# A change to a kernel

A Trainium2 kernel in raw Bass. Each change is traced through the code before it is run; then its result is given, and at the end why.

## The inputs

From the reference program:

~~~python
kernel_name = 'mk_adj_preln_d2_adj_512_f18b28'
~~~

The reference program's inputs, by name, type and shape:

~~~text
x: float32 [64, 256, 512]
adj: bool [64, 256, 256]
L0_gnn_Wq: float32 [512, 256]
L0_gnn_Wk: float32 [512, 256]
L0_gnn_Wv: float32 [512, 256]
L0_gnn_Wo: float32 [256, 512]
L0_gnn_bo: float32 [512]
L1_gnn_map_w: float32 [512, 512]
L1_gnn_map_b: float32 [512]
L1_gnn_q_w: float32 [512, 512]
L1_gnn_q_b: float32 [512]
L1_gnn_k_w: float32 [512, 512]
L1_gnn_k_b: float32 [512]
L1_gnn_gcn_map_w: float32 [512, 512]
L1_gnn_gcn_map_b: float32 [512]
L1_gnn_gcn_W: float32 [64, 64]
~~~

## The kernel

This version passes the check below. Parts that the changes do not touch are left out, as marked.

~~~python
from contextlib import ExitStack
import numpy as np
import concourse.bass as bass
from concourse import mybir
F32 = mybir.dt.float32
F32R = mybir.dt.float32r
U8 = mybir.dt.uint8
ALU = mybir.AluOpType
ACT = mybir.ActivationFunctionType
PASSES = ((0, 0), (0, 1), (1, 0))
LN_EPS = 1e-5
COS_EPS = 1e-8
# ... lines 13 to 15 left out
def gnn_two_layers(nc, x, adj, wq, wk, wv, wo, bo, map_t, map_b, q_t, q_b, k_t, k_b, gcn_map, gcn_map_b, gcn_t, out):
    G, N, D = x.shape
    C = N // 128
    KT = D // 128
    DH = 64
    INNER = wq.shape[1]
    H0, H1 = INNER // DH, D // DH
# ... lines 23 to 51 stand in the diff
    with ctx:
        def sb(name, shape, dt=F32):
            return ctx.enter_context(nc.sbuf_tensor(name, shape, dt))
        w_qkv = sb("w_qkv", [128, 2, 3, KT, INNER], F32R)
        w_o = sb("w_o", [128, 2, PAIRS0, D], F32R)
        w_map = sb("w_map", [128, 2, KT, D], F32R)
        w_q = sb("w_q", [128, 2, KT, D], F32R)
        w_k = sb("w_k", [128, 2, KT, D], F32R)
        w_v = sb("w_v", [128, 2, KT, D], F32R)
        bias_o = sb("bias_o", [128, D])
        bias_v = sb("bias_v", [128, D])
        bias_m = sb("bias_m", [128, KT])
        bias_q = sb("bias_q", [128, KT])
# ... lines 65 to 71 stand in the diff
        x_in = sb("x_in", [128, C, D])
        x_mid = sb("x_mid", [128, C, D])
        x_res = sb("x_res", [128, C, D])
        h = sb("h", [128, C, D])
        hT = sb("hT", [128, 2, KT, N], F32R)
        qkm = sb("qkm", [128, 2, KT, N], F32R)
        v0 = sb("v0", [128, C, INNER])
        prob0 = sb("prob0", [128, H0, C, N])
        ptm = sb("ptm", [128, H0, C * N])
        m32 = ptm[:, 0:2, :].rearrange("p a (b n) -> p (a b) n", n=N)
        msq = ptm[:, 2:4, :].rearrange("p a (b n) -> p (a b) n", n=N)
        oT0 = sb("oT0", [128, 2, PAIRS0, N], F32R)
        nrm = sb("nrm", [128, 2, KT, N], F32R)
        q1 = sb("q1", [128, 2, KT, N], F32R)
        k1 = sb("k1", [128, 2, KT, N], F32R)
        v1 = sb("v1", [128, C, D])
# ... lines 88 to 94 stand in the diff
        adj8 = sb("adj8", [128, C, N], U8)
        mask0 = sb("mask0", [128, C, N])
        mask1 = sb("mask1", [128, C, N])
        keep = sb("keep", [128, C, 2])
        stats = sb("stats", [128, C, 6])
        mv = sb("mv", [128, C, 2])
        var_e = sb("var_e", [128, C])
        rstd = sb("rstd", [128, C])
        nmax0 = sb("nmax0", [128, H0, C])
        esum0 = sb("esum0", [128, H0, C])
        rsum0 = sb("rsum0", [128, H0, C])
# ... lines 106 to 117 stand in the diff
            return ctx.enter_context(nc.semaphore(name))
        passed_sync, passed_gpsimd, passed_vector = count("passed_sync"), count("passed_gpsimd"), count("passed_vector")
        stage_in = [count(f"stage_in{k}") for k in range(4)]
        stage_hi = count("stage_hi")
        stage_lo = count("stage_lo")
# ... lines 123 to 126 left out
        fold_full = count("fold_full")
        fold_half = count("fold_half")
        fold_hi = count("fold_hi")
        fold_done = count("fold_done")
        x_loaded = count("x_loaded")
        adj_loaded = count("adj_loaded")
        res_moved = count("res_moved")
        stored = count("stored")
        product_full = count("product_full")
        product_done = count("product_done")
        high_done = count("high_done")
        pT_ready = count("pT_ready")
        stat_done = count("stat_done")
        var_done = count("var_done")
        h_ready = count("h_ready")
        mask0_ready = count("mask0_ready")
        mid_ready = count("mid_ready")
# ... lines 144 to 154 left out
        masked = count("masked")
        exp1_done = count("exp1_done")
        gram_full = count("gram_full")
        gated = count("gated")
# ... lines 159 to 163 left out
        fac_steps = count("fac_steps")
        rel_done = count("rel_done")
        res_added = count("res_added")
        def rounds(eng, body):
            body(None, 0, True)
            with nc.Fori(0, G - 2, engines=[eng.engine], hint_back_edge=True) as a:
# ... lines 170 to 177 stand in the diff
        def halves(w, dst):
            v = w.rearrange("(k p) n -> p k n", p=128)
            return [(v[:, 2 * i:2 * i + 2, :], [dst[:, s, 2 * i:2 * i + 2, :] for s in range(2)]) for i in range(KT // 2)]
        PIECES = [(w.rearrange("(k p) n -> p k n", p=128), [w_qkv[:, s, i, :, :] for s in range(2)])
                  for i, w in enumerate((wq, wk, wv))]
        PIECES += [(wo.rearrange("(k p) n -> p k n", p=128), [w_o[:, s, :, :] for s in range(2)])]
        PIECES += halves(map_t, w_map) + halves(q_t, w_q) + halves(k_t, w_k)
# ... lines 185 to 192 stand in the diff
            with nc.allow_non_contiguous_dma("small biases, once"):
                sp.dma_start(x_in[:, :, :], x[0].rearrange("(c p) d -> p c d", p=128)).then_inc(x_loaded, 16)
                sp.dma_start(adj8[:, :, :], adj[0].rearrange("(c p) j -> p c j", p=128)).then_inc(adj_loaded, 16)
                for k, (src, _) in enumerate(PIECES):
                    if EARLIER[k]:
                        sp.wait_ge(stage_lo, EARLIER[k][-1] + 1)
                        sp.sem_inc(passed_sync, 1)
                    if k == 3:
                        sp.wait_ge(pick_made, 1)
                    dst = slots[SLOT[k]].rearrange("p (a n) -> p a n", n=src.shape[2])
                    sp.dma_start(dst, src).then_inc(stage_in[SLOT[k]], 16)
            def body(a, n, more):
                if more:
                    sp.wait_ge(h_ready, 4 * n + 2)
                    sp.sem_inc(passed_sync, 1)
                    sp.wait_ge(mid_ready, 2 * n + 2)
                    sp.sem_inc(passed_sync, 1)
                    sp.dma_start(x_in[:, :, :], x[n + 1].rearrange("(c p) d -> p c d", p=128)).then_inc(x_loaded, 16)
                if a is not None:
                    sp.wait_ge(res_added, pairs(a, PAIRS1))
                    sp.sem_inc(passed_sync, 1)
                    sp.dma_start(out[a].rearrange("(c p) d -> p c d", p=128), x_res[:, :, :]).then_inc(stored, 16)
                if n is not None:
                    sp.wait_ge(product_done, out_of_psum(n, "wo1"))
                    sp.sem_inc(passed_sync, 1)
                    if a is not None:
                        sp.wait_ge(stored, 16 * a + 16)
                        sp.sem_inc(passed_sync, 1)
                    else:
                        sp.wait_ge(stage_lo, len(PIECES))
                        sp.sem_inc(passed_sync, 1)
                    sp.dma_start(x_res[:, :, :], x_mid[:, :, :]).then_inc(res_moved, 16)
                    if more:
                        sp.wait_ge(keep_ready, n + 1)
                        sp.sem_inc(passed_sync, 1)
                        sp.dma_start(adj8[:, :, :], adj[n + 1].rearrange("(c p) j -> p c j", p=128)).then_inc(adj_loaded, 16)
            rounds(sp, body)
            sp.wait_ge(stored, 16 * G)
            sp.sem_inc(passed_sync, 1)
        @block.gpsimd
        def _(pool):
# ... lines 234 to 236 left out
            g.memset(pick_f[:, :, :], 0.0).then_inc(made, 1)
# ... lines 238 to 245 left out
            for r in range(2):
                pool.wait_ge(made, 7 + r)
                rows = pick_f[32 * r:32 * r + 8, :, :].rearrange("p t (e d) -> p t e d", d=DH)
                g.affine_select(out=rows, in_=rows, compare_op=ALU.not_equal, fill=1.0, base=0,
                                pattern=[[-2, PAIRS1], [-1, 2], [0, DH]], channel_multiplier=1).then_inc(made, 1)
            pool.sem_inc(res_added, PAIRS1)
            pool.sem_inc(nlow_done, 2)
            def rstd_of(k):
                pool.wait_ge(stat_done, 4 * k + 4)
                pool.sem_inc(passed_gpsimd, 1)
                g.tensor_scalar(var_e[:, :], mv[:, :, 1], 1.0, LN_EPS, ALU.mult, ALU.add).then_inc(var_done, 1)
                pool.wait_ge(var_done, 2 * k + 1)
                pool.sem_inc(passed_gpsimd, 1)
                g.tensor_tensor(rstd[:, :], var_e[:, :], minus_half[:, 0:C], ALU.pow).then_inc(var_done, 1)
            pool.wait_ge(made, 9)
            rstd_of(0)
            with nc.allow_non_contiguous_dma("small biases, once"):
                g.dma_start(bias_o[:, :], bo.partition_broadcast(128)).then_inc(small_in, 16)
                for dst, src in ((bias_m, map_b), (bias_q, q_b), (bias_k, k_b)):
                    g.dma_start(dst[:, :], src.rearrange("(k p) -> p k", p=128)).then_inc(small_in, 16)
                for half in range(2):
                    part = slice(64 * half, 64 * half + 64)
                    heads = slice(4 * half, 4 * half + 4)
                    g.dma_start(gcn_rows[part, :, :], gcn_map.rearrange("(h p) d -> p h d", p=DH)[:, heads, :]).then_inc(gcn_in, 16)
# ... lines 270 to 276 stand in the diff
                        pool.sem_inc(passed_gpsimd, 1)
                        if a is not None:
                            pool.wait_ge(product_done, out_of_psum(a, "s3"))
                            pool.sem_inc(passed_gpsimd, 1)
                        g.tensor_scalar(mask0[:, :, :], adj8[:, :, :], FLT_MAX, -FLT_MAX, ALU.mult, ALU.add).then_inc(mask0_ready, 1)
                    elif kind == "mid":
                        if a is None:
                            pool.wait_ge(small_in, 64)
                            pool.wait_ge(stage_lo, 5)
                        else:
                            pool.wait_ge(res_moved, 16 * a + 16)
                            pool.wait_ge(h_ready, 4 * a + 4)
                        pool.wait_ge(x_loaded, 16 * n + 16)
                        for c in range(C):
                            g.tensor_tensor(x_mid[:, c, :], x_in[:, c, :], bias_o[:, :], ALU.add).then_inc(mid_ready, 1)
# ... lines 292 to 295 left out
                    elif kind == "back":
                        pool.wait_ge(rel_done, pairs(a, p) + 1)
                        if p == 0:
                            pool.wait_ge(res_moved, 16 * a + 16)
                        part = x_res[:, :, 128 * p:128 * p + 128]
                        g.tensor_tensor(part, part, rel[:, :, :], ALU.add).then_inc(res_added, 1)
                    elif kind[:3] == "sum":
                        hd = int(kind[3])
                        pool.wait_ge(rsum0_done, H0 * n + hd + 1)
                        pool.sem_inc(passed_gpsimd, 1)
# ... lines 306 to 318 stand in the diff
                            pool.sem_inc(passed_gpsimd, 1)
                        g.tensor_scalar(mask1[:, :, :], adj8[:, :, :], MASKED_L1, 0.0, ALU.mult, ALU.add).then_inc(mask1_ready, 1)
                        for c in range(C):
                            first = adj8[:, c, 0:2]
                            last = g.tensor_scalar(keep[:, c, 0:1], first[:, 0:1], -1.0, 1.0, ALU.mult, ALU.add)
                            last = g.tensor_scalar(keep[:, c, 1:2], first[:, 0:1], -1.0, 1.0, ALU.mult, ALU.add)
# ... lines 325 to 331 stand in the diff
        @block.scalar
        def _(act):
            s_ = nc.scalar
            def split_high(k):
                act.wait_ge(stage_in[SLOT[k]], 16 * len(EARLIER[k]) + 16)
                s_.activation(flat(PIECES[k][1][0]), slots[SLOT[k]], ACT.Copy).then_inc(stage_hi, 1)
            for k in range(4):
                split_high(k)
            act.sem_inc(exp1_done, 4 * PAIRS1)
# ... lines 341 to 353 stand in the diff
                            act.wait_ge(masked, pairs(a, p, 4) + 2 * e + c + 1)
                            e_sl = att[:, p % 2, e, c, :]
                            s_.activation(e_sl, e_sl, ACT.Exp, bias=nmax1[:, p, c, e:e + 1], scale=-1.0,
                                          accum_out=esum1[:, p, c, e:e + 1]).then_inc(exp1_done, 1)
                    elif kind == "turn":
                        for e in range(2):
                            act.wait_ge(t_full, pairs(a, p, 2) + e + 1)
                            act.wait_ge(uv_full, pairs(a, p))
                            s_.activation(uT[:, e, :], t_bank[e][:, :], ACT.Copy).then_inc(uT_ready, 1)
                    elif kind == "value":
                        act.wait_ge(uv_full, pairs(a, p) + 1)
                        act.wait_ge(o_full, pairs(a, p))
                        s_.activation(oT1[:, :], t_bank[0][:, 0:N], ACT.Copy).then_inc(oT1_ready, 1)
                    elif kind[:2] == "ht":
                        t = 2 * "ab".index(kind[3])
                        act.wait_ge(product_full, in_psum(n, kind))
                        s_.activation(flat(hT[:, 0, t:t + 2, :]), bank[bank_of[kind]][:, :], ACT.Relu).then_inc(high_done, 1)
                    elif kind[:2] == "qk":
                        w, t = int(kind[2]) % 2, int(kind[2]) // 2
                        act.wait_ge(product_full, in_psum(n, kind))
                        s_.activation(qkm[:, 0, 2 * w + t, :], bank[bank_of[kind]][:, 0:N], ACT.Copy).then_inc(high_done, 1)
                    elif kind == "av":
                        act.wait_ge(product_full, in_psum(n, kind))
                        s_.activation(flat(oT0[:, 0, :, :]), bank[bank_of[kind]][:, :], ACT.Copy).then_inc(high_done, 1)
                    elif kind in ("exp0", "exp1", "exp2", "exp3"):
                        hd = int(kind[3])
# ... lines 380 to 401 left out
        def _(dve):
            v_ = nc.vector
            dve.sem_inc(product_done, len(BY_VECTOR))
            dve.sem_inc(masked, 4 * PAIRS1)
            dve.sem_inc(gated, 4 * PAIRS1)
            dve.sem_inc(fac_steps, 3 * PAIRS1)
            dve.sem_inc(rel_done, PAIRS1)
            def row_stats(src, c):
                v_.bn_stats(stats[:, c, :], src[:, c, :]).then_inc(stat_done, 1)
            def mean_var(k):
                for c in range(C):
                    dve.wait_ge(stat_done, 4 * k + c + 1)
                    dve.sem_inc(passed_vector, 1)
                    v_.bn_aggr(mv[:, c, :], stats[:, c, :]).then_inc(stat_done, 1)
            def normalise(k, src):
                dve.wait_ge(var_done, 2 * k + 2)
                for c in range(C):
                    v_.tensor_scalar(h[:, c, :], src[:, c, :], mv[:, c, 0:1], rstd[:, c:c + 1], ALU.subtract, ALU.mult).then_inc(h_ready, 1)
            dve.wait_ge(made, 9)
            v_.tensor_copy(pick[:, :, :], pick_f[:, :, :]).then_inc(pick_made, 1)
            dve.wait_ge(x_loaded, 16)
            row_stats(x_in, 0)
            row_stats(x_in, 1)
            mean_var(0)
            normalise(0, x_in)
            def split_low(k):
                high, low = PIECES[k][1]
                dve.wait_ge(stage_hi, k + 1)
                v_.tensor_tensor(flat(low), slots[SLOT[k]], flat(high).bitcast(F32), ALU.subtract).then_inc(stage_lo, 1)
# ... lines 431 to 448 stand in the diff
                        else:
                            dve.wait_ge(fold_full, KT + 1)
                            v_.tensor_copy(bias_v[:, :], bank[0][:, :]).then_inc(fold_done, 1)
                    if kind in BY_VECTOR:
                        full = bank[bank_of[kind]]
                        if kind in ("s0", "s1", "s2", "s3"):
                            if kind == "s0":
                                dve.wait_ge(mask0_ready, n + 1)
                            dve.wait_ge(product_full, in_psum(n, kind))
                            dve.sem_inc(passed_vector, 1)
# ... lines 459 to 465 stand in the diff
                            dve.wait_ge(mask1_ready, a + 1)
                        dve.wait_ge(t_full, pairs(a, p, 2) - 2)
                        dve.sem_inc(passed_vector, 1)
                        for e in range(2):
                            for c in range(C):
                                v_.tensor_tensor_reduce(out=att[:, p % 2, e, c, :], in0=score_bank[e][:, c * N:c * N + N], in1=mask1[:, c, :],
                                                        scale=-SCALE, scalar=FLT_MAX, op0=ALU.add, op1=ALU.min,
                                                        accum_out=nmax1[:, p, c, e:e + 1]).then_inc(masked, 1)
                    elif kind == "cos":
                        dve.wait_ge(gram_full, pairs(a, p) + 1)
                        for e in range(2):
                            for c in range(C):
                                dve.wait_ge(exp1_done, pairs(a, p, 4) + 2 * e + c + 1)
                                e_sl = att[:, p % 2, e, c, :]
                                v_.scalar_tensor_tensor(e_sl, gram_bank[e][:, c * N:c * N + N], COS_THRESHOLD, e_sl, ALU.is_gt, ALU.mult,
# ... lines 481 to 499 stand in the diff
                        v_.scalar_tensor_tensor(flat(hT[:, 1, t:t + 2, :]), full[:, :], 0.0, flat(hT[:, 0, t:t + 2, :]).bitcast(F32),
                                                ALU.max, ALU.subtract).then_inc(product_done, 1)
                    elif kind[:2] == "qk":
                        w, t = int(kind[2]) % 2, int(kind[2]) // 2
                        v_.tensor_tensor(qkm[:, 1, 2 * w + t, :], full[:, 0:N], qkm[:, 0, 2 * w + t, :].bitcast(F32), ALU.subtract).then_inc(product_done, 1)
                    elif kind == "v0":
                        v_.tensor_copy(flat(v0[:, :, :]), full[:, :]).then_inc(product_done, 1)
                    elif kind in ("s0", "s1", "s2", "s3"):
                        hd = int(kind[1])
# ... lines 509 to 513 left out
                    elif kind[:3] == "sum":
                        hd = int(kind[3])
                        dve.wait_ge(exp0_done, H0 * n + hd + 1)
                        v_.reciprocal(rsum0[:, hd, :], esum0[:, hd, :]).then_inc(rsum0_done, 1)
                    elif kind == "av":
                        v_.tensor_tensor(flat(oT0[:, 1, :, :]), full[:, :], flat(oT0[:, 0, :, :]).bitcast(F32), ALU.subtract).then_inc(product_done, 1)
                    elif kind in ("wo0", "wo1"):
                        c = int(kind[2])
                        dve.wait_ge(mid_ready, 2 * n + c + 1)
                        v_.tensor_tensor(x_mid[:, c, :], full[:, :], x_mid[:, c, :], ALU.add).then_inc(product_done, 1)
                        dve.wait_ge(product_done, out_of_psum(n, kind))
# ... lines 525 to 552 left out
                    elif kind == "rt":
                        v_.tensor_copy(rnT[0:H1, :], full[0:H1, 0:N]).then_inc(rt_high, 1)
                        dve.wait_ge(rt_high, n + 1)
                        v_.tensor_tensor(rnT[32:32 + H1, :], full[0:H1, 0:N], rnT[0:H1, :].bitcast(F32), ALU.subtract).then_inc(product_done, 1)
                    elif kind in ("bc0", "bc1"):
                        t = 2 * int(kind[2])
                        v_.tensor_tensor(flat(m32[:, t:t + 2, :]), full[:, :], flat(m32[:, t:t + 2, :]), ALU.mult).then_inc(product_done, 1)
            rounds(dve, body)
        @block.tensor
        def _(pe):
            t_ = nc.tensor
            pe.wait_ge(made, 9)
            pe.sem_inc(score_full, PAIRS1)
            pe.sem_inc(gram_full, PAIRS1)
            pe.sem_inc(t_full, 2 * PAIRS1)
            pe.sem_inc(uv_full, PAIRS1)
            pe.sem_inc(o_full, PAIRS1)
            def fold(kt):
                if kt == 0:
                    pe.wait_ge(pick_made, 3)
                if kt == KT:
                    pe.wait_ge(fold_done, KT)
                for half in range(2):
                    part = slice(64 * half, 64 * half + 64)
                    for i in range(4):
                        hd = 4 * half + i
                        left = gcn_rows[part, i, kt * 128:kt * 128 + 128] if kt < KT else gcn_bb[part, i, :]
                        last = t_.matmul(bank[kt % KT][:, hd * DH:hd * DH + DH], left, gcn_w[part, :], start=True, stop=True)
                    if half == 0:
# ... lines 582 to 587 stand in the diff
                        b = 2 * outer + c
                        last = t_.transpose(dst[:, b * 128:b * 128 + 128], src_of(outer, c), ident[:, :])
                return last
            def project(dst, w, t, rhs, chunks=range(KT)):
                for k in chunks:
                    for i, (ws, rs) in enumerate(PASSES):
# ... lines 594 to 602 left out
            def head_products(banks, left, right):
                last = [None, None]
                for c in range(C):
                    for i, (ls, rs) in enumerate(PASSES):
                        for e in range(2):
                            r = slice(64 * e, 64 * e + 64)
                            last[e] = t_.matmul(banks[e][:, c * N:c * N + N], left[r, ls, c * 128:c * 128 + 128], right[r, rs, :],
                                                start=(i == 0), stop=(i == 2))
                return last
            def values(dst, v, hd0, rhs):
                for jc in range(C):
                    for e in range(2):
                        last = t_.matmul(dst[64 * e:64 * e + 64, :], v[:, jc, (hd0 + e) * DH:(hd0 + e + 1) * DH], rhs(e, jc),
# ... lines 616 to 625 stand in the diff
                        else:
                            pe.wait_ge(stage_lo, {"qk0": 3, "wo0": 4, "m0": 6, "q0": 8, "k0": 10}[kind])
                    if kind in PRODUCTS:
                        full = bank[bank_of[kind]]
                    if kind == "score":
                        pe.wait_ge(product_done, out_of_psum(a, f"k{p}"))
                        pe.wait_ge(masked, pairs(a, p, 4))
# ... lines 633 to 647 stand in the diff
                                pe.wait_ge(rel_done, pairs(a, p))
                            transposes(t_bank[e], lambda jc, c: att[:, p % 2, e, c, jc * 128:jc * 128 + 128]).then_inc(t_full, 1)
                    elif kind == "value":
                        pe.wait_ge(uT_ready, pairs(a, p, 2) + 2)
                        if p == 0:
                            pe.wait_ge(product_done, out_of_psum(a, "vv1"))
                        values(t_bank[0][:, 0:N], v1, 2 * p, lambda e, jc: uT[:, e, jc * N:jc * N + N]).then_inc(uv_full, 1)
                    elif kind == "back":
                        pe.wait_ge(oT1_ready, pairs(a, p) + 1)
                        for c in range(C):
                            last = t_.transpose(t_bank[1][:, c * 128:c * 128 + 128], oT1[:, c * 128:c * 128 + 128], ident[:, :])
# ... lines 659 to 741 stand in the diff
            rounds(pe, body)
def build(nc, args):
    gnn_two_layers(nc, *args)
def kernel(x, adj, L0_gnn_Wq, L0_gnn_Wk, L0_gnn_Wv, L0_gnn_Wo, L0_gnn_bo, L1_gnn_map_w, L1_gnn_map_b, L1_gnn_q_w,
# ... lines 746 to 765 left out
~~~

## The check

Each version is built for the chip and then run in the instruction-level simulator with its race detector on. The run must end, and the outputs must be finite and agree with the reference within bounds. A version can fail by a data race, a semaphore race, a deadlock, NaN or inf, wrong values, a read of memory that it has not written, or a refusal by the build. The simulator fills memory that was never written with NaN and refuses most reads of bytes that still belong to an earlier tile.

## Change 1, to the kernel above

~~~diff
--- before.py
+++ after.py
@@ -23,29 +23,26 @@
     PAIRS0, PAIRS1 = H0 // 2, H1 // 2
     SCALE = DH ** -0.5
     assert (C, KT, H0, H1) == (2, 4, 4, 8)
-    ORDER = ["ht0a", "ht0b", ("unit", 0), ("unit", 1), ("score", 0), "qk0", "mask0", "qk1", "qk2", "s0", "s1",
-             "exp0", "qk3", ("exp_a", 0), ("exp_b", 0), "v0", ("cos", 0), "mid", "exp1", "s2", "sum0", ("turn", 0),
-             "exp2", ("factor", 0), "s3", "exp3", ("score", 1), "sum1", ("value", 0), ("exp_a", 1), ("exp_b", 1),
-             "sum2", ("cos", 1), "pt0", "pt1", "sum3", ("back", 0), "pt2", ("turn", 1), "pt3", ("score", 2), "av",
-             ("value", 1), ("exp_a", 2), ("factor", 1), ("exp_b", 2), ("back", 1), "wo0", ("cos", 2), "wo1",
-             ("factor", 2), ("turn", 2), "norm1", ("score", 3), ("value", 2), ("back", 2), "ht1a", "ht1b",
-             ("exp_a", 3), ("exp_b", 3), ("cos", 3), "m0", ("turn", 3), "m1", "m2", "stats0", ("value", 3), "vv0",
-             ("factor", 3), "rstd0", "m3", "vv1", "q0", "norm0", "k0", "ss", "q1", ("back", 3), "q2", "k1", "rt",
-             "q3", "k2", "bc0", "bc1", "k3"]
-    PRODUCTS = [s for s in ORDER if isinstance(s, str) and s[:3] not in ("exp", "sum", "sta", "rst", "nor", "mas", "mid")]
-    BORROWED = {"ht0a": 4, "ht0b": 5, "s0": 4, "s1": 5, "ss": 0, "rt": 1, "bc0": 2, "bc1": 3}
-    LONG = [s for s in PRODUCTS if s not in BORROWED]
-    assert len(LONG) % 2 == 0
-    bank_of = BORROWED | {s: 6 + k % 2 for k, s in enumerate(LONG)}
-    BY_VECTOR = [s for s in PRODUCTS if s[:2] != "pt"]
-    HIGHS = [s for s in PRODUCTS if s[:2] in ("ht", "qk", "av") or (s[0] in "mqk" and s[1].isdigit())]
+    TENSOR = ["ht0a", "ht0b", "qk0", "qk1", "qk2", ("score", 0), ("cos", 0), "s0", "s1", "qk3", "v0", ("turn", 0), "s2", "s3",
+              ("score", 1), ("cos", 1), ("value", 0), "pt0", ("back", 0), "pt1", ("turn", 1), "pt2", "pt3", ("score", 2), ("cos", 2),
+              ("value", 1), "av", ("back", 1), "wo0", "wo1", ("turn", 2), ("score", 3), ("cos", 3), ("value", 2), ("back", 2),
+              "ht1a", "ht1b", ("turn", 3), "m0", "m1", ("value", 3), "m2", "m3", ("back", 3), "ss", "vv0", "q0", "k0", "rt", "q1", "k1",
+              "bc0", "bc1", "vv1", "q2", "k2", "q3", "k3"]
+    SCALAR = ["ht0a", "ht0b", ("unit", 0), ("unit", 1), "qk0", "qk1", "qk2", ("exp_a", 0), ("exp_b", 0), "qk3", "exp0", "exp1", ("turn", 0), ("exp_a", 1), ("exp_b", 1), "exp2", "exp3", ("value", 0), "pt0", "pt1", ("turn", 1), "pt2", "pt3", ("exp_a", 2), ("exp_b", 2), ("value", 1), "av", ("turn", 2), ("exp_a", 3), ("exp_b", 3), ("value", 2), "ht1a", "ht1b", ("turn", 3), "m0", "m1", ("value", 3), "m2", "m3", "q0", "k0", "q1", "k1", "q2", "k2", "q3", "k3"]
+    VECTOR = ["ht0a", "ht0b", "qk0", "qk1", "qk2", ("score", 0), "s0", "s1", "qk3", ("cos", 0), ("factor", 0), "sum0", "sum1", "s2", "s3", "v0", ("score", 1), "sum2", "sum3", ("cos", 1), ("factor", 1), ("back", 0), ("score", 2), ("cos", 2), ("factor", 2), "av", ("back", 1), "wo0", "wo1", ("score", 3), "norm1", ("cos", 3), ("factor", 3), ("back", 2), "ht1a", "ht1b", "stats0", "m0", "m1", "m2", "m3", ("back", 3), "ss", "vv0", "q0", "k0", "norm0", "rt", "q1", "k1", "bc0", "bc1", "vv1", "q2", "k2", "q3", "k3"]
+    POOL = [("unit", 0), ("unit", 1), "mask0", "mid", "sum0", "sum1", "sum2", "sum3", ("back", 0), ("back", 1), "rstd1", "m0", "m1", ("back", 2), "rstd0", "m2", "m3", "pow", ("back", 3), "mask1"]
+    PRODUCTS = [s for s in TENSOR if isinstance(s, str)]
+    assert len(PRODUCTS) % 2 == 0
+    bank_of = {s: 6 + k % 2 for k, s in enumerate(PRODUCTS)}
+    TURNED = [s for s in PRODUCTS if s[:2] == "pt"]
+    BY_VECTOR = [s for s in VECTOR if s in PRODUCTS]
+    HIGHS = [s for s in SCALAR if s[:2] in ("ht", "qk", "av") or (isinstance(s, str) and s[0] in "mqk" and s[1].isdigit())]
     def in_psum(n, name):
         return len(PRODUCTS) * n + PRODUCTS.index(name) + 1
     def out_of_psum(n, name):
         return len(BY_VECTOR) * (n + 1) + BY_VECTOR.index(name) + 1
-    def room(n, name):
-        k = LONG.index(name) - 2
-        return out_of_psum(n, LONG[k]) - (0 if k >= 0 else len(BY_VECTOR))
+    def high_of(n, name):
+        return len(HIGHS) * n + HIGHS.index(name) + 1
     def pairs(a, p, steps=1):
         return steps * PAIRS1 * (a + 1) + steps * p
     ctx = ExitStack()
@@ -65,7 +62,7 @@
         bias_k = sb("bias_k", [128, KT])
         ident = sb("ident", [128, 128])
         half_of = sb("half_of", [128, 2])
-        pick = sb("pick", [40, PAIRS1, 128], F32R)
+        pick = sb("pick", [128, PAIRS1, 128], F32R)
         minus_half = sb("minus_half", [128, 16])
         gcn_w = sb("gcn_w", [128, DH])
         gcn_b = sb("gcn_b", [128, H1 // 2])
@@ -88,7 +85,7 @@
         att = sb("att", [128, 2, 2, C, N])
         uT = sb("uT", [128, 2, C * N])
         oT1 = sb("oT1", [128, N])
-        pick_f = uT[0:40, 0, :].rearrange("p (t m) -> p t m", m=128)
+        pick_f = uT[:, 0, :].rearrange("p (t m) -> p t m", m=128)
         gcn_bb = v1[:, 0, :].rearrange("p (h m) -> p h m", m=128)
         gcn_rows = att[:, :, :, :, :].rearrange("p a b c n -> p (a b c n)").rearrange("p (h d) -> p h d", d=D)
         rel = sb("rel", [128, C, 128])
@@ -106,12 +103,12 @@
         nmax1 = sb("nmax1", [128, PAIRS1, C, 2])
         esum1 = sb("esum1", [128, PAIRS1, C, 2])
         usum1 = sb("usum1", [128, PAIRS1, C, 2])
-        den1 = sb("den1", [128, C, 2])
-        rec1 = sb("rec1", [128, C, 2])
-        fac1 = sb("fac1", [128, C, 2])
+        den1 = sb("den1", [128, PAIRS1, C, 2])
+        rec1 = sb("rec1", [128, PAIRS1, C, 2])
+        fac1 = sb("fac1", [128, PAIRS1, C, 2])
         ssq = sb("ssq", [128, C * H1])
         rn = sb("rn", [128, C * H1])
-        rnT = sb("rnT", [40, N], F32R)
+        rnT = sb("rnT", [128, N], F32R)
         bank = [ctx.enter_context(nc.psum_tensor(f"bank{b}", [128, 512], F32)) for b in range(8)]
         score_bank, gram_bank, t_bank = bank[0:2], bank[2:4], bank[4:6]
         def count(name):
@@ -170,8 +167,8 @@
                 body(a, a + 1, True)
             body(G - 2, G - 1, False)
             body(G - 1, None, False)
-        def steps(a, n, more):
-            return [s for s in ORDER if (isinstance(s, tuple) and a is not None)
+        def steps(order, a, n, more):
+            return [s for s in order if (isinstance(s, tuple) and a is not None)
                     or (isinstance(s, str) and n is not None and (more or s not in ("stats0", "rstd0", "norm0")))]
         def flat(ap):
             return ap.rearrange("p a b -> p (a b)")
@@ -185,8 +182,11 @@
         slots = [flat(t[:, :, :]) for t in (x_mid, x_res, v1, uT)]
         SLOT = [0, 1, 2, 3, 0, 1, 3, 1, 3, 1]
         EARLIER = [[j for j in range(k) if SLOT[j] == SLOT[k]] for k in range(len(PIECES))]
-        SPLIT_AT = {"qk0": 4, "qk2": 5, "v0": 6, "s2": 7, "pt0": 8, "pt2": 9}
-        FOLD_AT = {"s2": 0, "pt0": 1, "av": 2, "wo0": 3, "ht1a": 4}
+        SPLIT_HIGH = {"qk0": 4, "qk2": 5, "exp0": 6, "exp2": 7, "pt0": 8, "pt2": 9}
+        SPLIT_LOW = {"qk0": 4, "qk2": 5, "s0": 6, "s2": 7, "sum2": 8, "av": 9}
+        FOLD = {"s2": 0, "pt0": 1, "av": 2, "wo0": 3, "ht1a": 4}
+        FOLD_HIGH = {"exp2": 0, "pt1": 1, "av": 2, "ht1a": 3}
+        FOLD_LOW = {"s2": 0, "sum3": 1, "av": 2, "wo0": 3, "ht1a": 4}
         block = ctx.enter_context(nc.Block())
         @block.sync
         def _(sp):
@@ -270,7 +270,7 @@
                     g.dma_start(gcn_w[part, :], gcn_t).then_inc(gcn_in, 16)
                     g.dma_start(gcn_b[part, :], gcn_map_b.rearrange("(h p) -> p h", p=DH)[:, heads]).then_inc(gcn_in, 16)
             def body(a, n, more):
-                for s in steps(a, n, more):
+                for s in steps(POOL, a, n, more):
                     kind, p = s if isinstance(s, tuple) else (s, None)
                     if kind == "mask0":
                         pool.wait_ge(adj_loaded, 16 * n + 16)
@@ -306,13 +306,13 @@
                         for c in range(C):
                             last = g.tensor_scalar(prob0[:, hd, c, :], prob0[:, hd, c, :], rsum0[:, hd, c:c + 1], 0.0, ALU.mult, ALU.add)
                         last.then_inc(prob0_done, 1)
-                    elif kind == "wo1":
+                    elif kind == "rstd1":
                         rstd_of(2 * n + 1)
                     elif kind in ("m0", "m1", "m2", "m3"):
                         t = int(kind[1])
                         pool.wait_ge(product_done, out_of_psum(n, kind))
                         g.tensor_tensor(msq[:, t, :], m32[:, t, :], m32[:, t, :], ALU.mult).then_inc(msq_done, 1)
-                    elif kind == "rt":
+                    elif kind == "mask1":
                         if a is not None:
                             pool.wait_ge(masked, pairs(a, PAIRS1, 4))
                             pool.wait_ge(fac_steps, pairs(a, PAIRS1, 3))
@@ -325,7 +325,7 @@
                         last.then_inc(keep_ready, 1)
                     elif kind == "rstd0":
                         rstd_of(2 * n + 2)
-                    elif kind == "ss":
+                    elif kind == "pow":
                         pool.wait_ge(product_done, out_of_psum(n, "ss"))
                         g.tensor_tensor(rn[:, :], ssq[:, :], minus_half[:, :], ALU.pow).then_inc(rn_done, 1)
             rounds(pool, body)
@@ -341,13 +341,14 @@
             act.sem_inc(uT_ready, 2 * PAIRS1)
             act.sem_inc(oT1_ready, PAIRS1)
             def body(a, n, more):
-                for s in steps(a, n, more):
+                for s in steps(SCALAR, a, n, more):
                     kind, p = s if isinstance(s, tuple) else (s, None)
-                    if a is None and kind in SPLIT_AT:
-                        split_high(SPLIT_AT[kind])
-                    if a is None and kind in FOLD_AT and FOLD_AT[kind] < KT:
-                        act.wait_ge(fold_full, FOLD_AT[kind] + 1)
-                        s_.activation(w_v[:, 0, FOLD_AT[kind], :], bank[FOLD_AT[kind]][:, :], ACT.Copy).then_inc(fold_hi, 1)
+                    if a is None and kind in SPLIT_HIGH:
+                        split_high(SPLIT_HIGH[kind])
+                    if a is None and kind in FOLD_HIGH:
+                        kt = FOLD_HIGH[kind]
+                        act.wait_ge(fold_full, kt + 1)
+                        s_.activation(w_v[:, 0, kt, :], bank[kt][:, :], ACT.Copy).then_inc(fold_hi, 1)
                     if kind in ("exp_a", "exp_b"):
                         e = "ab".index(kind[4])
                         for c in range(C):
@@ -431,18 +432,18 @@
             for k in range(4):
                 split_low(k)
             def body(a, n, more):
-                for s in steps(a, n, more):
+                for s in steps(VECTOR, a, n, more):
                     kind, p = s if isinstance(s, tuple) else (s, None)
-                    if a is None and kind in SPLIT_AT:
-                        split_low(SPLIT_AT[kind])
+                    if a is None and kind in SPLIT_LOW:
+                        split_low(SPLIT_LOW[kind])
                     if a is None and kind == "s0":
                         v_.memset(rnT[:, :].bitcast(F32), 0.0).then_inc(pick_made, 1)
                         dve.wait_ge(gcn_in, 96)
                         v_.tensor_copy(gcn_bb[:, :, :], gcn_b[:, :].rearrange("p (h o) -> p h o", o=1).to_broadcast([128, H1 // 2, 128])).then_inc(pick_made, 1)
                     if a is None and kind == "m0":
                         dve.wait_ge(small_in, 64)
-                    if a is None and kind in FOLD_AT:
-                        kt = FOLD_AT[kind]
+                    if a is None and kind in FOLD_LOW:
+                        kt = FOLD_LOW[kind]
                         if kt < KT:
                             dve.wait_ge(fold_hi, kt + 1)
                             v_.tensor_tensor(w_v[:, 1, kt, :], bank[kt][:, :], w_v[:, 0, kt, :].bitcast(F32), ALU.subtract).then_inc(fold_done, 1)
@@ -459,7 +460,7 @@
                         else:
                             dve.wait_ge(product_full, in_psum(n, kind))
                         if kind in HIGHS:
-                            dve.wait_ge(high_done, len(HIGHS) * n + HIGHS.index(kind) + 1)
+                            dve.wait_ge(high_done, high_of(n, kind))
                     if kind == "score":
                         dve.wait_ge(score_full, pairs(a, p) + 1)
                         if p == 0:
@@ -481,19 +482,19 @@
                                                         accum_out=usum1[:, p, c, e:e + 1]).then_inc(gated, 1)
                     elif kind == "factor":
                         dve.wait_ge(gated, pairs(a, p, 4) + 4)
-                        v_.tensor_tensor(den1[:, :, :], esum1[:, p, :, :], usum1[:, p, :, :], ALU.add).then_inc(fac_steps, 1)
+                        v_.tensor_tensor(den1[:, p, :, :], esum1[:, p, :, :], usum1[:, p, :, :], ALU.add).then_inc(fac_steps, 1)
                         dve.wait_ge(fac_steps, pairs(a, p, 3) + 1)
-                        v_.reciprocal(rec1[:, :, :], den1[:, :, :]).then_inc(fac_steps, 1)
+                        v_.reciprocal(rec1[:, p, :, :], den1[:, p, :, :]).then_inc(fac_steps, 1)
                         dve.wait_ge(fac_steps, pairs(a, p, 3) + 2)
                         dve.wait_ge(keep_ready, a + 1)
-                        v_.tensor_tensor(fac1[:, :, :], rec1[:, :, :], keep[:, :, :], ALU.mult).then_inc(fac_steps, 1)
+                        v_.tensor_tensor(fac1[:, p, :, :], rec1[:, p, :, :], keep[:, :, :], ALU.mult).then_inc(fac_steps, 1)
                     elif kind == "back":
                         dve.wait_ge(fac_steps, pairs(a, p, 3) + 3)
                         dve.wait_ge(o_full, pairs(a, p) + 1)
                         dve.wait_ge(res_added, pairs(a, p))
                         v_.scalar_tensor_tensor(rel[:, :, :].rearrange("p c (e d) -> p (c e) d", d=DH),
                                                 t_bank[1][:, 0:N].rearrange("p (x d) -> p x d", d=DH), 0.0,
-                                                fac1[:, :, :].rearrange("p c (e o) -> p (c e) o", o=1).to_broadcast([128, 2 * C, DH]),
+                                                fac1[:, p, :, :].rearrange("p c (e o) -> p (c e) o", o=1).to_broadcast([128, 2 * C, DH]),
                                                 ALU.max, ALU.mult).then_inc(rel_done, 1)
                     elif kind[:2] == "ht":
                         t = 2 * "ab".index(kind[3])
@@ -582,6 +583,13 @@
                         last.then_inc(fold_half, 1)
                         pe.wait_ge(fold_half, kt + 1)
                 last.then_inc(fold_full, 1)
+            def empty(n, name):
+                k = PRODUCTS.index(name) - 2
+                m = n if k >= 0 else n - 1
+                if PRODUCTS[k] in TURNED:
+                    pe.wait_ge(pT_ready, H0 * m + TURNED.index(PRODUCTS[k]) + 1)
+                else:
+                    pe.wait_ge(product_done, out_of_psum(m, PRODUCTS[k]))
             def transposes(dst, src_of):
                 for outer in range(2):
                     for c in range(C):
@@ -616,10 +624,10 @@
                                          start=(jc == 0), stop=(jc == C - 1))
                 return last
             def body(a, n, more):
-                for s in steps(a, n, more):
+                for s in steps(TENSOR, a, n, more):
                     kind, p = s if isinstance(s, tuple) else (s, None)
-                    if a is None and kind in FOLD_AT:
-                        fold(FOLD_AT[kind])
+                    if a is None and kind in FOLD:
+                        fold(FOLD[kind])
                     if a is None and kind in ("qk0", "wo0", "m0", "q0", "k0", "vv0"):
                         if kind == "vv0":
                             pe.wait_ge(fold_done, KT + 1)
@@ -633,15 +641,11 @@
                         head_products(score_bank, q1[:, :, p, :], k1[:, :, p, :])[1].then_inc(score_full, 1)
                     elif kind == "cos":
                         pe.wait_ge(nlow_done, 2 * a + 2 + p // 2 + 1)
-                        if p == 0:
-                            pe.wait_ge(product_done, out_of_psum(a, "bc1"))
                         pe.wait_ge(gated, pairs(a, p, 4))
                         head_products(gram_bank, nrm[:, :, p, :], nrm[:, :, p, :])[1].then_inc(gram_full, 1)
                     elif kind == "turn":
                         for e in range(2):
                             pe.wait_ge(gated, pairs(a, p, 4) + 2 * e + 2)
-                            if p == 0 and n is not None:
-                                pe.wait_ge(product_done, out_of_psum(n, ("s0", "s1")[e]))
                             if e == 0:
                                 pe.wait_ge(oT1_ready, pairs(a, p))
                             else:
@@ -659,83 +663,76 @@
                         last.then_inc(o_full, 1)
                     elif kind[:2] == "ht":
                         t = 2 * "ab".index(kind[3])
-                        if kind[2] == "0":
-                            pe.wait_ge(h_ready, 4 * n + 2)
-                            if a is not None:
-                                pe.wait_ge(rel_done, pairs(a, 0))
-                        else:
-                            pe.wait_ge(h_ready, 4 * n + 4)
-                            pe.wait_ge(product_done, room(n, kind))
+                        pe.wait_ge(h_ready, 4 * n + (2 if kind[2] == "0" else 4))
+                        empty(n, kind)
                         transposes(full, lambda k, c: h[:, c, (t + k) * 128:(t + k + 1) * 128]).then_inc(product_full, 1)
                     elif kind[:2] == "qk":
                         w, t = int(kind[2]) % 2, int(kind[2]) // 2
-                        pe.wait_ge(product_done, room(n, kind))
+                        empty(n, kind)
                         for chunks in (range(2), range(2, 4)):
                             pe.wait_ge(product_done, out_of_psum(n, "ht0a" if chunks[0] == 0 else "ht0b"))
                             last = project(full[:, 0:N], lambda s2, k: w_qkv[:, s2, w, k, :], t, hT, chunks)
                         last.then_inc(product_full, 1)
                     elif kind == "v0":
                         pe.wait_ge(product_done, out_of_psum(n, "ht0b"))
-                        pe.wait_ge(product_done, room(n, kind))
+                        empty(n, kind)
                         for c in range(C):
                             last = project_rows(full[:, c * INNER:c * INNER + INNER], hT, KT, c, lambda s2, k: w_qkv[:, s2, 2, k, :])
                         last.then_inc(product_full, 1)
                     elif kind in ("s0", "s2"):
                         t = int(kind[1]) // 2
                         pe.wait_ge(product_done, out_of_psum(n, f"qk{2 * t + 1}"))
-                        if kind == "s2":
-                            pe.wait_ge(product_done, room(n, "s3"))
+                        empty(n, f"s{2 * t}")
+                        empty(n, f"s{2 * t + 1}")
                         pair_banks = [full, bank[bank_of[f"s{2 * t + 1}"]]]
                         for last in head_products(pair_banks, qkm[:, :, t, :], qkm[:, :, 2 + t, :]):
                             last.then_inc(product_full, 1)
                     elif kind[:2] == "pt":
                         hd = int(kind[2])
                         pe.wait_ge(prob0_done, H0 * n + hd + 1)
-                        if hd < 2:
-                            pe.wait_ge(product_done, room(n, kind))
-                        else:
-                            pe.wait_ge(pT_ready, H0 * n + hd - 1)
+                        empty(n, kind)
                         transposes(full, lambda jc, c: prob0[:, hd, c, jc * 128:jc * 128 + 128]).then_inc(product_full, 1)
                     elif kind == "av":
                         pe.wait_ge(pT_ready, H0 * n + H0)
+                        empty(n, kind)
                         for t in range(PAIRS0):
                             last = values(full[:, t * N:t * N + N], v0, 2 * t, lambda e, jc: ptm[:, 2 * t + e, jc * N:jc * N + N])
                         last.then_inc(product_full, 1)
                     elif kind in ("wo0", "wo1"):
                         pe.wait_ge(product_done, out_of_psum(n, "av"))
+                        empty(n, kind)
                         project_rows(full[:, :], oT0, PAIRS0, int(kind[2]), lambda s2, k: w_o[:, s2, k, :]).then_inc(product_full, 1)
                     elif kind in ("m0", "m1", "m2", "m3"):
-                        pe.wait_ge(product_done, room(n, kind))
+                        empty(n, kind)
                         for chunks in (range(2), range(2, 4)):
                             pe.wait_ge(product_done, out_of_psum(n, "ht1a" if chunks[0] == 0 else "ht1b"))
                             last = project(full[:, 0:N], lambda s2, k: w_map[:, s2, k, :], int(kind[1]), hT, chunks)
                         last.then_inc(product_full, 1)
                     elif kind in ("vv0", "vv1"):
                         pe.wait_ge(product_done, out_of_psum(n, "ht1b"))
-                        pe.wait_ge(product_done, room(n, kind))
+                        empty(n, kind)
                         project_rows(full[:, :], hT, KT, int(kind[2]), lambda s2, k: w_v[:, s2, k, :]).then_inc(product_full, 1)
                     elif kind[0] in "qk" and kind[1].isdigit():
                         pe.wait_ge(product_done, out_of_psum(n, "m3"))
-                        pe.wait_ge(product_done, room(n, kind))
+                        empty(n, kind)
                         w = {"q": w_q, "k": w_k}[kind[0]]
                         project(full[:, 0:N], lambda s2, k: w[:, s2, k, :], int(kind[1]), qkm).then_inc(product_full, 1)
                     elif kind == "ss":
                         pe.wait_ge(msq_done, KT * n + KT)
-                        if a is not None:
-                            pe.wait_ge(masked, pairs(a, PAIRS1, 4))
+                        empty(n, kind)
                         for t in range(KT):
                             for c in range(C):
                                 last = t_.matmul(full[:, c * H1 + 2 * t:c * H1 + 2 * t + 2], msq[:, t, c * 128:c * 128 + 128], half_of[:, :], start=True, stop=True)
                         last.then_inc(product_full, 1)
                     elif kind == "rt":
                         pe.wait_ge(rn_done, n + 1)
+                        empty(n, kind)
                         for c in range(C):
                             last = t_.transpose(full[0:H1, c * 128:c * 128 + 128], rn[:, c * H1:c * H1 + H1], ident[:, :])
                         last.then_inc(product_full, 1)
                     elif kind in ("bc0", "bc1"):
                         pe.wait_ge(product_done, out_of_psum(n, "rt"))
-                        if a is not None:
-                            pe.wait_ge(gated, pairs(a, PAIRS1, 4))
+                        empty(n, kind)
                         for t in range(2):
                             last = t_.matmul(full[:, t * N:t * N + N], pick[:, 2 * int(kind[2]) + t, :], rnT[:, :], start=True, stop=True)
                         last.then_inc(product_full, 1)
~~~

### Trace

1. The hunks in order, with what each touches.
- The single ORDER list becomes TENSOR, SCALAR, VECTOR and POOL. BORROWED and LONG are dropped, every product alternates between banks 6 and 7, `room` is dropped, and TURNED and `high_of` are added.
- `pick` and `rnT` grow from 40 to 128 partitions, and `pick_f` becomes `uT[:, 0, :]`.
- `den1`, `rec1` and `fac1` gain a pair index.
- `steps` takes an order. SPLIT_AT and FOLD_AT split into per-engine maps (SPLIT_HIGH, SPLIT_LOW, FOLD, FOLD_HIGH, FOLD_LOW), touching `stage_hi`, `stage_lo`, `fold_hi`, `fold_done`.
- On Pool, the steps wo1, rt and ss are renamed rstd1, mask1 and pow.
- ACT and DVE use the new maps, and `high_of` indexes `high_done`.
- PE gets `empty(n, name)`, which waits on `pT_ready` or `product_done`. The waits tied to borrowed banks are removed.

2. Counts. PRODUCTS, 0-based: ht0a 0, ht0b 1, qk0 2, qk1 3, qk2 4, s0 5, s1 6, qk3 7, v0 8, s2 9, s3 10, pt0 11, pt1 12, pt2 13, pt3 14, av 15, wo0 16, wo1 17, ht1a 18, ht1b 19, m0 to m3 20 to 23, ss 24, vv0 25, q0 26, k0 27, rt 28, q1 29, k1 30, bc0 31, bc1 32, vv1 33, q2 34, k2 35, q3 36, k3 37. That is 38, so the even assertion holds. VECTOR has no pt step, so BY_VECTOR has 34 entries: ht0a, ht0b, qk0, qk1, qk2, s0, s1, qk3, s2, s3, v0, av and so on. `dve.sem_inc(product_done, len(BY_VECTOR))` starts `product_done` at 34.

3. Are the first `empty` waits met? For ht0a, k = -2 and m = -1, so PRODUCTS[-2] is q3 and the target is 0 + 32 + 1 = 33. For ht0b it is k3, target 34. Both are covered by the initial 34. For qk0, k = 0 names ht0a, target 35, which DVE reaches. These close.

4. `pick` and `rnT`. `uT[:, 0, :]` holds C*N = 512 elements, equal to 4 * 128, so the rearrange is exact. `g.memset(pick_f[:, :, :], 0.0)` now covers 128 rows, and the copy into `pick` covers 128 as well. `v_.memset(rnT[:, :].bitcast(F32), 0.0)` covers 128 rows before rt writes rows 0-7 and 32-39. The contraction over 128 rows therefore reads only written bytes, the extra ones zero. The DMA into uT is held by `sp.wait_ge(pick_made, 1)`. This closes.

5. `den1`, `rec1`, `fac1`. Each is [128, 4, 2, 2]. The factor step writes index p and the back step reads `fac1[:, p, :, :]` after `fac_steps` reaches pairs(a, p, 3) + 3. With factor 2 ahead of back 1 in VECTOR, a separate slot per pair is what keeps the values apart. This closes.

6. Round 0 (a None, n = 0), with tuple steps dropped. The engine orders are then:
- PE: ht0a, ht0b, qk0, qk1, qk2, s0, s1, qk3, v0, s2.
- ACT: ht0a, ht0b, qk0, qk1, qk2, qk3, exp0, exp1, exp2.
- DVE: ht0a, ht0b, qk0, qk1, qk2, s0, s1, qk3, sum0, sum1, s2, s3, v0.

Pieces 0 to 3 are split before the loop on ACT and DVE, so `stage_hi` = 4. At qk0 ACT runs `split_high(4)`, and DVE's `split_low(4)` waits for `stage_hi` 5. At qk2 piece 5 behaves the same way and leaves `stage_hi` = 6. Both pairs sit at the same step on the two engines, before the product wait of that step, so they close.

7. Does piece 6 close? SPLIT_HIGH has `"exp0": 6` and SPLIT_LOW has `"s0": 6`. DVE reaches s0 and first runs `split_low(SPLIT_LOW[kind])`, whose line is `dve.wait_ge(stage_hi, k + 1)`, so it needs `stage_hi` >= 7. The seventh increment is ACT's `split_high(6)`, issued at exp0.

ACT reaches exp0 only after its qk3 step, which holds `act.wait_ge(product_full, in_psum(n, kind))` with in_psum(0, "qk3") = 8.

PE signals 8 only in its qk3 step, after `empty(n, kind)`. There k = 7 - 2 = 5, PRODUCTS[5] is s0, which is not in TURNED, so it waits `product_done` >= out_of_psum(0, "s0") = 34 + 5 + 1 = 40.

8. Can 40 arrive otherwise? Before s0 DVE has drained ht0a, ht0b, qk0, qk1 and qk2, giving 34 + 5 = 39. The fortieth is s0's own drain, which stands after `split_low(6)` in program order on the in-order DVE queue. So DVE waits for ACT, ACT for PE, and PE for DVE. The printed increment of `stage_hi` is only in `split_high`. Parts of ACT's body are left out (380 to 401), but they belong to later branches of the step chain and to the start of the vector block.

9. Is PE at least able to pass s0? It waits for qk1 through `out_of_psum(n, "qk1")`, then `empty` of s0 (qk1, target 38) and of s1 (qk2, target 39). All are met, so s0 and s1 are issued and `product_full` reaches 7. PE then stands at qk3 with 39 against 40. The cycle is reached on every schedule.

10. The next place, supposing piece 6 were out of the way. PE's s2 step runs `empty(n, f"s{2 * t + 1}")`, that is s3: k = 10 - 2 = 8 names v0, target out_of_psum(0, "v0") = 34 + 10 + 1 = 45. VECTOR puts s2 and s3 before v0. DVE at s2 waits `product_full` >= in_psum(0, "s2") = 10, and PE has signalled only 9 by then. `product_done` stands at 42, after qk3. This second cycle depends on no weight piece and recurs in any round that has the s2, s3 and v0 steps.

11. Remaining places, briefly. With banks 4, 5 and 0 to 3 no longer borrowed by products, the removed waits on `rel_done`, `masked`, `gated` and bc1 guarded banks that the products no longer write. `rstd_of` on Pool keeps its count under the new name. `high_of` follows SCALAR order, in which ACT issues its increments. None of these comes before the stop in step 8.

12. Could a race be reported first? Up to PE's qk3, the reuse of banks 6 and 7 is ordered by `product_done` on the product two back, and DVE reads after both `product_full` and `high_done`. No unordered pair is seen in that stretch. The forecast is a hang in the first round: DVE at the low split of piece 6, ACT at qk3 and PE at qk3 wait on each other, with the s3/v0 cycle behind it. Both are certain on every schedule.

Verdict before the run: it deadlocks (chance of passing: 2 in 100).

### Result

The version deadlocked.

~~~text
DeadlockException: Deadlock detected!
simulate(): machine quiescent with 21 timeline(s) still parked — deadlock:
  core 0 I-1112: parked on SemWait { wait: SyncWait { sync_type: semaphore, id: 107, ant_name: Some("stage_hi"), wait_mode: sem_ge_imm, wait_value: Some(7), wait_reg: None }, receive_overhead_ns: 7 }
  core 0 I-209: parked on SemWait { wait: SyncWait { sync_type: semaphore, id: 131, ant_name: Some("rsum0_done"), wait_mode: sem_ge_imm, wait_value: Some(1), wait_reg: None }, receive_overhead_ns: 8 }
  core 0 I-2172: parked on SemWait { wait: SyncWait { sync_type: semaphore, id: 122, ant_name: Some("product_done"), wait_mode: sem_ge_imm, wait_value: Some(40), wait_reg: None }, receive_overhead_ns: 12 }
  core 0 I-506: parked on SemWait { wait: SyncWait { sync_type: semaphore, id: 121, ant_name: Some("product_full"), wait_mode: sem_ge_imm, wait_value: Some(8), wait_reg: None }, receive_overhead_ns: 8 }
[cut]
~~~

## Trying a fix

Step 7 found it: `stage_hi` 7 is DVE's `split_low(6)`, `product_full` 8 ACT's qk3, `product_done` 40 PE's qk3. The repair must put the low split behind s0's drain. Step 10's s3/v0 cycle is mended too, by VECTOR draining v0 first. The message is cut.

~~~diff
--- before.py
+++ after.py
@@ -30,5 +30,5 @@
               "bc0", "bc1", "vv1", "q2", "k2", "q3", "k3"]
     SCALAR = ["ht0a", "ht0b", ("unit", 0), ("unit", 1), "qk0", "qk1", "qk2", ("exp_a", 0), ("exp_b", 0), "qk3", "exp0", "exp1", ("turn", 0), ("exp_a", 1), ("exp_b", 1), "exp2", "exp3", ("value", 0), "pt0", "pt1", ("turn", 1), "pt2", "pt3", ("exp_a", 2), ("exp_b", 2), ("value", 1), "av", ("turn", 2), ("exp_a", 3), ("exp_b", 3), ("value", 2), "ht1a", "ht1b", ("turn", 3), "m0", "m1", ("value", 3), "m2", "m3", "q0", "k0", "q1", "k1", "q2", "k2", "q3", "k3"]
-    VECTOR = ["ht0a", "ht0b", "qk0", "qk1", "qk2", ("score", 0), "s0", "s1", "qk3", ("cos", 0), ("factor", 0), "sum0", "sum1", "s2", "s3", "v0", ("score", 1), "sum2", "sum3", ("cos", 1), ("factor", 1), ("back", 0), ("score", 2), ("cos", 2), ("factor", 2), "av", ("back", 1), "wo0", "wo1", ("score", 3), "norm1", ("cos", 3), ("factor", 3), ("back", 2), "ht1a", "ht1b", "stats0", "m0", "m1", "m2", "m3", ("back", 3), "ss", "vv0", "q0", "k0", "norm0", "rt", "q1", "k1", "bc0", "bc1", "vv1", "q2", "k2", "q3", "k3"]
+    VECTOR = ["ht0a", "ht0b", "qk0", "qk1", "qk2", ("score", 0), "s0", "s1", "qk3", ("cos", 0), ("factor", 0), "sum0", "sum1", "v0", "s2", "s3", ("score", 1), "sum2", "sum3", ("cos", 1), ("factor", 1), ("back", 0), ("score", 2), ("cos", 2), ("factor", 2), "av", ("back", 1), "wo0", "wo1", ("score", 3), "norm1", ("cos", 3), ("factor", 3), ("back", 2), "ht1a", "ht1b", "stats0", "m0", "m1", "m2", "m3", ("back", 3), "ss", "vv0", "q0", "k0", "norm0", "rt", "q1", "k1", "bc0", "bc1", "vv1", "q2", "k2", "q3", "k3"]
     POOL = [("unit", 0), ("unit", 1), "mask0", "mid", "sum0", "sum1", "sum2", "sum3", ("back", 0), ("back", 1), "rstd1", "m0", "m1", ("back", 2), "rstd0", "m2", "m3", "pow", ("back", 3), "mask1"]
     PRODUCTS = [s for s in TENSOR if isinstance(s, str)]
@@ -184,5 +184,5 @@
         EARLIER = [[j for j in range(k) if SLOT[j] == SLOT[k]] for k in range(len(PIECES))]
         SPLIT_HIGH = {"qk0": 4, "qk2": 5, "exp0": 6, "exp2": 7, "pt0": 8, "pt2": 9}
-        SPLIT_LOW = {"qk0": 4, "qk2": 5, "s0": 6, "s2": 7, "sum2": 8, "av": 9}
+        SPLIT_LOW = {"qk0": 4, "qk2": 5, "sum0": 6, "s2": 7, "sum2": 8, "av": 9}
         FOLD = {"s2": 0, "pt0": 1, "av": 2, "wo0": 3, "ht1a": 4}
         FOLD_HIGH = {"exp2": 0, "pt1": 1, "av": 2, "ht1a": 3}
~~~

At sum0 DVE has already drained s0, s1 and qk3, so ACT can reach exp0 and raise `stage_hi` to 7. With v0 drained before s2, PE's `empty` for s3 asks for 43, which DVE reaches without s2. The later splits and folds pair up when traced in order, and `out_of_psum` follows the list by itself. The risk is a wait or a buffer reuse in the left-out lines that the new orders upset. Chance of passing: 77 in 100.

The patched version passed the check.

The run confirms that both edits together end without a deadlock or race and with right values (in the simulator, not on a chip). They cure the fault and keep one step list per engine. "must put the low split behind s0's drain" is too strong: `"qk3": 6` in SPLIT_HIGH, in place of `"exp0": 6`, would break that cycle too by the same walk, though it was not run. The patch gives up the early low split of piece 6. Neither edit ran alone; no further place shows.

## Why change 1 failed

The rule comes from the code: on in-order queues with counted semaphores, a wait closes only if its producer can be reached without anything that the waiting engine issues later. The original kernel was protected because SPLIT_AT gave both engines `"v0": 6`, after qk3 in ORDER, and because qk3's `room` waited on qk1 while s0 sat in bank 4. ORDER also put v0 ahead of s2, so s3's `room` waited on an earlier drain.

A chip would hang too; the Trainium skill's page on debugging hangs names an unsatisfiable set of semaphore waits as a cause.

The trace in hindsight. The forecast was right, and steps 7 and 8 decided it. Step 11's last sentence is too wide: DVE already uses `high_of` at ht0a to qk2, before the stop. Step 8's remark on lines 380 to 401 rests on left-out lines; the parked `stage_hi` wait shows that nothing there supplied the seventh increment. Step 10's second cycle recounts correctly (45 against 42, with `product_full` 9 against 10), but no run showed it, and the patched version lacks it. The failing run left the later places of step 11 unsettled; the patched version passes through them with no fault reported.

To carry over. When one shared step list becomes a list per engine, or bank reuse tightens, walk each kind of round for every cross-engine hand-off keyed to a step; the first round here leaves out the tuple steps. Check that the producer's step can be reached without anything the consumer issues after its wait.
